# A change to a kernel

A Trainium2 kernel in raw Bass. Each change is traced through the code before it is run; then its result is given, and at the end why.

## The inputs

From the reference program:

~~~python
kernel_name = 'mk_gnn_preln_d1_gnn_r8_2a8192'
~~~

The reference program's inputs, by name, type and shape:

~~~text
x: float32 [12500, 256]
src: int32 [200000]
dst: int32 [200000]
edge_attr_32: float32 [200000, 32]
L0_gnn_W0: float32 [256, 256]
L0_gnn_a_src0: float32 [4, 64]
L0_gnn_a_dst0: float32 [4, 64]
L0_gnn_b0: float32 [256]
L0_gnn_W1: float32 [256, 256]
L0_gnn_a_src1: float32 [4, 64]
L0_gnn_a_dst1: float32 [4, 64]
L0_gnn_b1: float32 [256]
~~~

## The kernel

This version passes the check below. Parts that the changes do not touch are left out, as marked.

~~~python
from contextlib import ExitStack
import concourse.bass as bass
from concourse import mybir
ALU = mybir.AluOpType
ACT = mybir.ActivationFunctionType
AX = mybir.AxisListType
F32 = mybir.dt.float32
BF16 = mybir.dt.bfloat16
I32 = mybir.dt.int32
I16 = mybir.dt.int16
P = 128
BIG = 1.0e30
def wide(ap, axis, n):
    shape = list(ap.shape)
    return ap.unsqueeze(axis).broadcast_to(shape[:axis] + [n] + shape[axis:])
def two_layer_graph_attention(nc, x, src, dst, edge_attr, W0, a_src0, a_dst0, b0, W1, a_src1, a_dst1, b1, out):
    N, D = x.shape
    E = src.shape[0]
    H, C = a_src0.shape
    HC = H * C
    HW = C + 2
    ROW = H * HW
    KC = D // P
    SLOTS = 14
    CH = SLOTS * P
    CHUNKS = -(-E // CH)
    FULL = E // CH
    TAIL = E - FULL * CH
    NB = 4
    STEPS = -(-(CHUNKS + N // P) // (2 * NB)) * (2 * NB)
    HALF_STEPS = STEPS // 2
    CAP = 20000.0
    LEAST = 1.0e-30
    PARTS = [(0, 4), (4, 7), (7, 10), (10, SLOTS)]
    DVE_PARTS = 3
    QUARTERS = 4
    assert CHUNKS == FULL + 1 and CHUNKS % NB == 0 and CHUNKS < P and D == HC and KC == 2 and N < CAP
    GROUP = 4
    GROUPS = N // (GROUP * P)
    REST = N - GROUPS * GROUP * P
    XB = 4
    TURNS = GROUPS // XB
    assert GROUPS % XB == 0 and P < REST <= 2 * P
    with ExitStack() as ctx:
        def sb(name, shape, dt=F32):
            return ctx.enter_context(nc.sbuf_tensor(name, shape, dt))
        def sem(name):
            return ctx.enter_context(nc.semaphore(name))
        def dram(name, shape, dt):
            return nc.dram_tensor(name, shape, dt, kind="Internal").ap()
        table = [dram("table0", [N, ROW], F32), dram("table1", [N, ROW], F32)]
        E_DST, E_FIRST, E_LAST, E_TURN, E_SRC = range(5)
        edges = dram("edges", [CHUNKS + 1, P, 5 * SLOTS], F32)
        dst_row = dram("dst_row", [CHUNKS + 1, CH], I16)
        M_A, M_B, M_X, M_Y = range(4)
        marks = dram("marks", [CHUNKS + 1, 4 * P], F32)
        bank = [ctx.enter_context(nc.psum_tensor(f"bank{i}", [P, 512], F32)) for i in range(8)]
# ... lines 58 to 60 left out
        own_part = bank[6][:, HC:2 * HC].rearrange("p (h c) -> p h c", h=H)
        rows_all = sb("rows_all", [P, NB, SLOTS, ROW])
        G = [rows_all[:, u] for u in range(NB)]
        G4 = [g.rearrange("p t (h c) -> p t h c", h=H) for g in G]
        CR = CHUNKS + 1
# ... lines 66 to 80 left out
        w_ext = sb("w_ext", [P, 2, KC, ROW])
# ... lines 82 to 100 left out
        nth = sb("nth", [HALF_STEPS, 2])
        until = sb("until", [HALF_STEPS, 2])
        F_BASE, F_HEIR, F_CHUNK = range(3)
        field = sb("field", [HALF_STEPS, 3, 2])
        steps = sb("steps", [P, 3, 2 * STEPS])
        T_CHUNK, T_BASE = range(2)
# ... lines 107 to 119 left out
        edge = [sb(f"edge{u}", [P, 5, SLOTS]) for u in range(NB)]
# ... lines 121 to 128 left out
        SQ = 32
        QUADS = P // SQ
        logit_p = sb("logit_p", [P, QUADS * (P + SQ)], BF16)
        part = [logit_p[:].rearrange("p (q w) -> p q w", q=QUADS)[:, :, j * 2 * H:(j + 1) * 2 * H].rearrange("p q (k h) -> p q k h", h=H) for j in range(3)]
        node_logit = sb("node_logit", [P, SLOTS * SQ])
        logit_r = sb("logit_r", [P, 2, H])
        PITCH = SLOTS + 1
# ... lines 136 to 140 left out
        RP = P + 3
# ... lines 142 to 154 left out
        edge_max = sb("edge_max", [P, H])
        node_z = sb("node_z", [P, 3, H])
        node_l = sb("node_l", [P, 3, H])
        node_d = sb("node_d", [P, 2, H])
        no_old = sb("no_old", [P, H])
        old_max = sb("old_max", [P, H])
        least_max = sb("least_max", [P, H])
        share = sb("share", [P, 2, H])
        old_part = sb("old_part", [P, H, C + 1])
        total = sb("total", [P, H, HW])
        weight = sb("weight", [P, H])
        inv = sb("inv", [P, H])
        summed = sb("summed", [P, H, C])
        mean_o = sb("mean_o", [P, HC])
        heir = sb("heir", [P, P])
        no_heir = sb("no_heir", [P, 1])
        act_o = [sb(f"act_o{k}", [P, D]) for k in range(2)]
        act_oT = sb("act_oT", [P, KC, P])
        row1 = sb("row1", [P, ROW])
        y_out = [sb(f"y_out{k}", [P, D]) for k in range(2)]
        pad_ready, const_ready, cast_ready = sem("pad_ready"), sem("const_ready"), sem("cast_ready")
        w_landed, a_landed, bias_landed = sem("w_landed"), sem("a_landed"), sem("bias_landed")
        dst_landed, src_landed, base_landed = sem("dst_landed"), sem("src_landed"), sem("base_landed")
        base_ready, bases_done = sem("base_ready"), sem("bases_done")
        edges_ready, edges_stored = sem("edges_ready"), sem("edges_stored")
        bases_read, w_ext_ready = sem("bases_read"), sem("w_ext_ready")
        prep_step, edge_step = sem("prep_step"), sem("edge_step")
        steps_ready, fields_ready, fields_done = sem("steps_ready"), sem("fields_ready"), sem("fields_done")
        gathers_begun, aggr_begun, loads_begun = sem("gathers_begun"), sem("aggr_begun"), sem("loads_begun")
# ... lines 184 to 211 left out
        block = ctx.enter_context(nc.Block())
        def group_rows(ap, q, size):
            return ap[bass.ds(q * (GROUP * P), size * P), :].rearrange("(t p) c -> p t c", p=P)
        class Group:
            def __init__(self, i, j):
                self.i, self.j = i, j
                self.q = i * XB + j
                self.xb, self.turn = j % XB, i + j // XB
                self.b, self.n = j % 2, i * (XB // 2) + j // 2
                self.last = isinstance(self.q, int) and self.q == GROUPS
                self.sizes = LAST if self.last else WHOLE
        class Step:
            def __init__(self, eng, L, r, rounds_, u, counts):
                self.L, self.u, self.r = L, u % NB, r
                self.eng, self.counts, self.at = eng, counts, u
                self.i = r + L * (rounds_ + 1) + u // NB if L else r + u // NB
                self.k = self.i * NB + self.u
                self.half = u % 2
            def done(self, back):
                at = self.at + NB + 1 - back
                if at not in self.counts:
                    value = self.k + (NB + 1 - back)
                    self.counts[at] = value if isinstance(value, int) else self.eng.snap(value)
                return self.counts[at]
            def landed(self, each):
                return self.i * each + each
        ROLES = 5
        assert ROLES == NB + 1
        def pipeline(eng, body):
            rounds_ = eng.value_load(rounds[0:1, 0:1], min_val=CHUNKS // NB - 1, max_val=STEPS // NB - 1)
            for L in range(2):
                def run(r, first, counts, n=ROLES, skip=0):
                    body(*[None if j < skip or j >= n else Step(eng, L, r, rounds_, first + j, counts) for j in range(ROLES)])
                counts = {}
                for j in range(ROLES - 1):
                    run(0, j + 1 - ROLES, counts, skip=ROLES - 1 - j)
                with eng.Fori(0, rounds_) as r:
                    counts = {}
                    for j in range(NB):
                        run(r, j, counts)
                counts = {}
                for j in range(NB):
                    run(rounds_, j, counts, n=NB - j)
        CONSTS, ALL_CONSTS = 9, 17
        WHOLE, LAST = [P] * GROUP, [P, REST - P]
        @block.sync
        def _(sp):
            for one in from_one:
                for each in one:
                    nc.sync.sem_inc(each, 1)
            for L, W in enumerate((W0, W1)):
                sp.dma_start(w_in[:, L], W.rearrange("(k p) c -> p k c", p=P)).then_inc(w_landed, 16)
# ... lines 264 to 266 left out
            def load_group(g):
                if not g.last:
                    sp.dma_start(xg[g.xb][:], group_rows(x, g.q, GROUP)).then_inc(x_landed[g.xb], 16)
                else:
                    r = GROUPS * GROUP * P
                    sp.dma_start(xg[g.xb][:, 0, :], x[r:r + P, :]).then_inc(x_landed[g.xb], 16)
                    sp.dma_start(xg[g.xb][0:g.sizes[1], 1, :], x[r + P:N, :]).then_inc(x_landed[g.xb], 16)
# ... lines 274 to 276 left out
            sp.dma_start(dst_c[96:FULL, :], dst[96 * CH:FULL * CH].rearrange("(c e) -> c e", e=CH)).then_inc(dst_landed, 16)
            sp.dma_start(dst_c[FULL:CHUNKS, 0:TAIL], dst[FULL * CH:E].rearrange("(c e) -> c e", c=1)).then_inc(dst_landed, 16)
            sp.dma_start(before_i[1:CHUNKS, :], dst[0:FULL * CH].rearrange("(c e) -> c e", e=CH)[:, CH - 1:CH],
                         allow_slow_non_contiguous=True).then_inc(dst_landed, 16)
# ... lines 281 to 327 left out
        def _(pool):
            step = [0]
            def link(ins):
                step[0] += 1
                ins.then_inc(const_ready, 1)
                pool.wait_ge(const_ready, step[0])
# ... lines 334 to 362 left out
            def then(ins):
                done[0] += 1
                ins.then_inc(edge_step, 1)
                pool.wait_ge(edge_step, done[0])
# ... lines 367 to 376 left out
            for f in (E_FIRST, E_LAST, E_TURN):
                then(nc.gpsimd.tensor_scalar(e[:, :, f, :], e[:, :, f, :], BIG, 1.0, ALU.mult, ALU.mult))
            pool.wait_ge(src_landed, 16 * 3)
            then(nc.gpsimd.tensor_copy(e[:, :, E_SRC, :].bitcast(I32), src_c.rearrange("c (p t) -> c p t", t=SLOTS)))
            nc.gpsimd.tensor_copy(before_f[:], before_i[:]).then_inc(edges_ready, 1)
            pool.wait_ge(edges_ready, 1)
            then(nc.gpsimd.tensor_scalar(cap_c.rearrange("c (t p) -> c t p", p=P), d.rearrange("c p t -> c t p"), CAP, 0.0, ALU.min, ALU.max))
            then(nc.gpsimd.tensor_copy(row_c[:], cap_c))
# ... lines 385 to 393 left out
            nc.gpsimd.tensor_scalar(m[:], m[:], BIG, 1.0, ALU.mult, ALU.mult).then_inc(edges_ready, 1)
            pool.wait_ge(edges_ready, 2)
            whole = edges_c.rearrange("c p f t -> c (p f t)")
            for ap, of in ((edges.rearrange("c p w -> c (p w)"), whole), (dst_row, row_c[:]), (marks, marks_c[:].rearrange("c k g -> c (k g)"))):
                pool.dma_start(ap[0:CHUNKS, :], of[0:CHUNKS, :]).then_inc(edges_stored, 16)
                pool.dma_start(ap[CHUNKS:CR, :], of[CHUNKS:CR, :]).then_inc(edges_stored, 16)
            pool.wait_ge(steps_ready, 1)
            pool.wait_ge(edges_stored, 16 * 6)
            rounds_ = pool.value_load(rounds[0:1, 0:1], min_val=CHUNKS // NB - 1, max_val=STEPS // NB - 1)
            for L in range(2):
                if L == 0:
                    pool.wait_ge(rows_stored[0], 16 * (GROUPS // 2 + 2))
                    pool.wait_ge(rows_stored[1], 16 * (GROUPS // 2))
                else:
                    pool.wait_ge(stored, (rounds_ + 1) * (16 * NB) + 16)
                    nc.gpsimd.sem_inc(gathers_begun, 1)
                with nc.gpsimd.Fori(0, rounds_ + 1) as r:
                    counts = {}
                    for u in range(NB):
                        t = Step(pool, L, r, rounds_, u, counts)
                        pool.wait_ge(s["sum_done"], t.done(3))
                        pool.wait_ge(s["edge_landed"][u], t.landed(16))
                        nc.gpsimd.sem_inc(gathers_begun, 1)
                        index = edge[u][:, E_SRC, :].bitcast(I32)
                        for j in range(SLOTS):
                            nc.gpsimd.indirect_dma_start(
                                out=G[u][:, j, :], out_offset=None, in_=table[L][0:N, :],
                                in_offset=bass.IndirectOffsetOnAxis(ap=index[:, j:j + 1], axis=0)).then_inc(s["landed"][u], 16)
        @block.scalar
        def _(act):
            for L, (a_s, a_d) in enumerate(((a_src0, a_dst0), (a_src1, a_dst1))):
                for k, a in enumerate((a_s, a_d)):
                    act.dma_start(a_b[:, L, k, :], a.rearrange("h c -> (h c)").partition_broadcast(P)).then_inc(a_landed, 16)
            act.wait_ge(pad_ready, 3)
            act.dma_start(src_c[0:96, :], src[0:96 * CH].rearrange("(c e) -> c e", e=CH)).then_inc(src_landed, 16)
            act.dma_start(src_c[96:FULL, :], src[96 * CH:FULL * CH].rearrange("(c e) -> c e", e=CH)).then_inc(src_landed, 16)
            act.dma_start(src_c[FULL:CHUNKS, 0:TAIL], src[FULL * CH:E].rearrange("(c e) -> c e", c=1)).then_inc(src_landed, 16)
            act.wait_ge(const_ready, 4)
            def norm_group(g):
# ... lines 433 to 439 left out
                for t, r in enumerate(g.sizes):
                    nc.scalar.activation(hn[g.b][0:r, t, :], xg[g.xb][0:r, t, :], ACT.Relu,
                                         bias=shift[g.b][0:r, t:t + 1], scale=rstd[g.b][0:r, t:t + 1]).then_inc(normed[g.b], 1)
            def move_rows(g):
                if not isinstance(g.n, int) or g.n > 0:
                    act.wait_ge(rows_stored[g.b], g.n * 16)
                for t, r in enumerate(g.sizes):
                    act.wait_ge(rows_done[t % 2], g.n * GROUP + g.b * GROUP // 2 + t // 2 + 1 + 1)
                    nc.scalar.activation(row0[g.b][0:r, t, :], bank[3 + t][0:r, 0:ROW], ACT.Identity).then_inc(rows_copied[g.b], 1)
            def store_group(g):
                act.wait_ge(rows_copied[g.b], g.n * GROUP + len(g.sizes) + 1)
                if not g.last:
                    act.dma_start(group_rows(table[0], g.q, GROUP), row0[g.b][:]).then_inc(rows_stored[g.b], 16)
                else:
                    r = GROUPS * GROUP * P
                    act.dma_start(table[0][r:r + P, :], row0[g.b][:, 0, :]).then_inc(rows_stored[g.b], 16)
                    act.dma_start(table[0][r + P:N, :], row0[g.b][0:g.sizes[1], 1, :]).then_inc(rows_stored[g.b], 16)
            norm_group(Group(0, 0))
            for j in range(XB):
# ... lines 459 to 472 left out
            act.wait_ge(steps_ready, 1)
            def weigh_last(t):
                t0, t1 = PARTS[DVE_PARTS]
                act.wait_ge(s["wcol_ready"], t.done(0))
                for j in range(t0, t1):
                    for h in range(H):
                        last = nc.scalar.activation(G4[t.u][:, j, h, 0:C], G4[t.u][:, j, h, 0:C], ACT.Copy,
                                                    scale=G4[t.u][:, j, h, C:C + 1])
                last.then_inc(s["act_weighted"], 1)
            def move_actT(t):
                if t.L == 0:
                    act.wait_ge(s["actT_done"], t.done(0))
                    nc.scalar.activation(act_oT[:], bank[6][:, 0:KC * P].rearrange("c (k n) -> c k n", n=P),
                                         ACT.Copy).then_inc(s["actT_copied"], 1)
            def shares(t):
                act.wait_ge(s["node_d_ready"], t.done(0))
                nc.scalar.activation(share[:], node_d[:], ACT.Exp).then_inc(s["share_ready"], 1)
                act.wait_ge(s["share_ready"], t.done(0))
                for h in range(H):
                    last = nc.scalar.activation(old_part[:, h, :], bank[5][:, h * HW:h * HW + C + 1], ACT.Copy, scale=share[:, 1, h:h + 1])
                last.then_inc(s["old_part_ready"], 1)
                for h in range(H):
                    last = nc.scalar.activation(own_part[:, h, :], self_row[t.u][:, h * HW:h * HW + C], ACT.Copy, scale=share[:, 0, h:h + 1])
                last.then_inc(s["own_part_ready"], 1)
            def exponentials(t):
                act.wait_ge(s["fall_ready"], t.done(0))
                nc.scalar.activation(edge_w.rearrange("p (t h) -> p h t", h=H), fall[:], ACT.Exp).then_inc(s["w_ready"], 1)
                act.wait_ge(s["w_ready"], t.done(0))
                nc.scalar.activation(G4[t.u][:, :, :, C], edge_w.rearrange("p (t h) -> p t h", h=H), ACT.Copy).then_inc(s["wcol_ready"], 1)
            def gelu(t):
                act.wait_ge(s["mean_ready"], t.done(0))
                nc.scalar.activation(act_o[t.half][:], mean_o[:], ACT.Gelu).then_inc(s["act_ready"], 1)
            def store(t):
                base = act.value_load(steps_i[0:1, T_BASE, bass.ds(t.k, 1)], min_val=0, max_val=N - P)
                if t.L == 0:
                    act.wait_ge(s["row_done"], t.done(0))
                    act.wait_ge(stored, t.k * 16 + 16)
                    nc.scalar.activation(row1[:], bank[7][:, 0:ROW], ACT.Copy).then_inc(s["row_copied"], 1)
                    act.wait_ge(s["row_copied"], t.done(0))
                    nc.scalar.sem_inc(stores_begun, 1)
                    act.dma_start(table[1][bass.ds(base, P), :], row1[:]).then_inc(stored, 16)
                else:
                    act.wait_ge(s["y_ready"], t.r * NB + t.at + 5)
                    act.wait_ge(stored, t.k * 16 + 16)
                    nc.scalar.sem_inc(stores_begun, 1)
                    act.dma_start(out[bass.ds(base, P), :], y_out[t.half][:]).then_inc(stored, 16)
            def act_body(stored_, finished, weighed, landed, known_):
                if weighed:
                    exponentials(weighed)
                if stored_:
                    move_actT(stored_)
                if weighed:
                    weigh_last(weighed)
                if finished:
                    shares(finished)
                if stored_:
                    store(stored_)
                if finished:
                    gelu(finished)
            pipeline(nc.scalar, act_body)
        @block.vector
        def _(dve):
            step = [0]
            def link(ins):
                step[0] += 1
                ins.then_inc(prep_step, 1)
                dve.wait_ge(prep_step, step[0])
            dve.wait_ge(const_ready, CONSTS)
            nc.vector.tensor_copy(iota_f[:], iota_i[:])
# ... lines 542 to 545 left out
            dve.wait_ge(bases_done, 1)
            nc.vector.tensor_copy(bases[:], bank[5][:, 0:CR]).then_inc(bases_read, 1)
            def extend_weights(L):
                wx = w_ext[:, L].rearrange("p k (h c) -> p k h c", h=H)
                for k in range(KC):
                    nc.vector.tensor_copy(wx[:, k, :, 0:C], w_in[:, L, k].rearrange("p (h c) -> p h c", h=H))
                for a in range(2):
                    link(nc.vector.tensor_tensor(w_a[:, a], w_in[:, L], wide(a_b[:, L, a], 1, KC), ALU.mult))
                for a in range(2):
                    last = nc.vector.tensor_reduce(wx[:, :, :, C + a], w_a[:, a].rearrange("p k (h c) -> p k h c", h=H), AX.X, ALU.add)
                return last
# ... lines 557 to 559 left out
            def find_gaps():
                dve.wait_ge(bases_read, 1)
                dve.wait_ge(cast_ready, 1)
                link(nc.vector.tensor_tensor(gap[:], bases[:, 1:CR], bases[:, 0:CHUNKS], ALU.subtract))
                link(nc.vector.tensor_copy(gap_i[:], gap[:]))
                link(nc.vector.tensor_scalar(gap_i[:], gap_i[:], 7, None, ALU.arith_shift_right))
            def find_windows():
                link(nc.vector.tensor_copy(windows[:], gap_i[:]))
                link(nc.vector.tensor_scalar(windows[:], windows[:], 1.0, None, ALU.add))
                link(nc.vector.tensor_tensor_scan(upto[:], windows[:], windows[:], 0.0, ALU.add, ALU.bypass))
                link(nc.vector.tensor_tensor(prior[:], upto[:], windows[:], ALU.subtract))
# ... lines 571 to 573 left out
            def find_chunks():
                link(nc.vector.tensor_tensor(few, wide(upto[0:hs, :], 1, 2), wide(step_no[0:hs, :], 2, CHUNKS), ALU.is_le))
                link(nc.vector.tensor_reduce(chunk_of[:], few, AX.X, ALU.add))
                link(nc.vector.tensor_tensor(pick[:], wide(iota_f[0:hs, 0:CR], 1, 2), wide(chunk_of[:], 2, CR), ALU.is_equal))
                link(nc.vector.tensor_reduce(inside[:], few, AX.X, ALU.add))
            def find_nths():
                link(nc.vector.tensor_tensor(some, few, wide(prior[0:hs, :], 1, 2), ALU.mult))
                link(nc.vector.tensor_reduce(nth[:], some, AX.X, ALU.add))
                link(nc.vector.tensor_tensor(nth[:], step_no[0:hs, :], nth[:], ALU.subtract))
                link(nc.vector.tensor_tensor(nth[:], nth[:], inside[:], ALU.mult))
            def find_ends():
                link(nc.vector.tensor_tensor(some, few, wide(bases[0:hs, 1:CR], 1, 2), ALU.mult))
                link(nc.vector.tensor_reduce(until[:], some, AX.X, ALU.add))
                link(nc.vector.tensor_tensor(picked[:], pick[:], wide(bases[0:hs, :], 1, 2), ALU.mult))
                link(nc.vector.tensor_reduce(field[:, F_BASE, :], picked[:], AX.X, ALU.add))
# ... lines 589 to 598 left out
            def count_rounds():
                link(nc.vector.tensor_scalar(quads_f[:], upto[:, CHUNKS - 1:CHUNKS], float(NB - 1), None, ALU.add))
                link(nc.vector.tensor_copy(quads_i[:], quads_f[:]))
                link(nc.vector.tensor_scalar(quads_i[:], quads_i[:], NB.bit_length() - 1, None, ALU.arith_shift_right))
                link(nc.vector.tensor_copy(quads_f[:], quads_i[:]))
                link(nc.vector.tensor_scalar(quads_f[:], quads_f[:], -1.0, None, ALU.add))
                link(nc.vector.tensor_copy(rounds[:], quads_f[:]))
            def spread_steps(L):
                dve.wait_ge(fields_done, 1)
                dve.wait_ge(const_ready, ALL_CONSTS)
                rounds_ = dve.value_load(rounds[0:1, 0:1], min_val=CHUNKS // NB - 1, max_val=STEPS // NB - 1)
                for f in range(3):
                    row = bank[7 * (1 - f // 2)][:, (f % 2) * STEPS:(f % 2 + 1) * STEPS]
                    to = steps[:, f, 0:STEPS] if L == 0 else steps[:, f, bass.ds((rounds_ + 1) * NB, STEPS)]
                    link(nc.vector.tensor_copy(to, row))
            def spread_integers(L):
                rounds_ = dve.value_load(rounds[0:1, 0:1], min_val=CHUNKS // NB - 1, max_val=STEPS // NB - 1)
                for row, f in ((T_CHUNK, F_CHUNK), (T_BASE, F_BASE)):
                    at = bass.ds(rounds_ * NB + NB, STEPS) if L else slice(0, STEPS)
                    link(nc.vector.tensor_copy(steps_i[:, row, at], steps[:, f, at]))
                return nc.vector.tensor_copy(steps[:, F_HEIR, bass.ds(rounds_ * NB + NB - 1, 1)], no_heir[:])
# ... lines 620 to 629 left out
            def scales_group(g):
                dve.wait_ge(sdev_done[g.b], g.n + 1)
                m = len(g.sizes)
                nc.vector.reciprocal(rstd[g.b][:, 0:m], sdev[g.b][:, 0:m]).then_inc(rstd_done[g.b], 1)
                dve.wait_ge(rstd_done[g.b], g.n + 1)
                nc.vector.scalar_tensor_tensor(out=shift[g.b][:, 0:m], in0=mv[g.b][:, 0:m, 0], scalar=-1.0,
                                               in1=rstd[g.b][:, 0:m], op0=ALU.mult, op1=ALU.mult).then_inc(shift_done[g.b], 1)
            def copy_tile(g, t):
                k = t % 2
                done = g.n * GROUP + g.b * GROUP // 2 + t // 2
                dve.wait_ge(rows_done[k], done + 1)
                dve.wait_ge(hnT_done[k], done + 1 + 1)
                nc.vector.tensor_copy(hnT[k][:, :, 0:g.sizes[t]],
                                      bank[1 + k][:, 0:KC * P].rearrange("c (k n) -> c k n", n=P)[:, :, 0:g.sizes[t]]
                                      ).then_inc(hnT_copied[k], 1)
            def between(g, after):
                copy_tile(g, 0)
                stats_group(after)
                copy_tile(g, 1)
                scales_group(after)
                for t in range(2, GROUP):
                    copy_tile(g, t)
            stats_group(Group(0, 0))
            scales_group(Group(0, 0))
            LIST = TURNS - 3
# ... lines 655 to 687 left out
            def logits_of(u):
                return self_row[u][:].rearrange("p (h c) -> p c h", h=H)[:, C:HW, :]
            def one_hots_of_nodes(t):
                dve.wait_ge(s["edge_landed"][t.u], t.landed(16))
                nc.vector.tensor_scalar(node[:], node_f[:], steps[:, F_BASE, bass.ds(t.k, 1)], None, ALU.add).then_inc(s["node_ready"], 1)
                nc.vector.tensor_copy(turn[:, 0:H * PITCH].rearrange("p (h t) -> p h t", t=PITCH)[:, :, 1:SLOTS],
                                      wide(edge[t.u][:, E_TURN, 1:SLOTS], 1, H)).then_inc(s["turn_ready"], 1)
                dve.wait_ge(s["carry_ready"], t.done(1))
                nc.vector.tensor_copy(runs[:, 0:1], runs[:, P:P + 1]).then_inc(s["prior_ready"], 1)
                dve.wait_ge(s["dst_landed"][t.half], (t.i * 2 + t.u // 2) * 16 + 16)
                dve.wait_ge(s["node_ready"], t.done(0))
                flat = onehotT[t.half][:].rearrange("d t e -> d (t e)")
                for n in range(QUARTERS):
                    of = slice(n * CH // QUARTERS, (n + 1) * CH // QUARTERS)
                    last = nc.vector.tensor_scalar(flat[:, of], dst_b[t.half][:, of], node[:, 0:1], None, ALU.is_equal)
                last.then_inc(s["onehotT_ready"], 1)
            def logit_parts(t):
                of = logits_of(t.u)
                dve.wait_ge(s["self_landed"][t.u], t.landed(16))
                nc.vector.tensor_copy(part[0], wide(of, 1, QUADS)).then_inc(s["part0_ready"], 1)
                dve.wait_ge(s["part0_ready"], t.done(0))
                nc.vector.tensor_tensor(logit_r[:], of, part[0][:, 0], ALU.subtract).then_inc(s["rest_ready"], 1)
                dve.wait_ge(s["rest_ready"], t.done(0))
                nc.vector.tensor_copy(part[1], wide(logit_r[:], 1, QUADS)).then_inc(s["part1_ready"], 1)
                dve.wait_ge(s["part1_ready"], t.done(0))
                nc.vector.tensor_tensor(part[2], wide(logit_r[:], 1, QUADS), part[1], ALU.subtract).then_inc(s["parts_ready"], 1)
            def weigh(t, nth):
                t0, t1 = PARTS[nth]
                if nth == 0:
                    dve.wait_ge(s["wcol_ready"], t.done(0))
                    nc.vector.tensor_tensor(G4[t.u][:, :, :, C + 1].rearrange("p t h -> p h t"), edge_w.rearrange("p (t h) -> p h t", h=H),
                                            value[:, 1, :, 0:SLOTS], ALU.mult).then_inc(s["wmax_ready"], 1)
                rows = G[t.u][:, t0:t1, :].rearrange("p t (h c) -> p (t h) c", h=H)
                nc.vector.tensor_tensor(rows[:, :, 0:C], rows[:, :, 0:C], wide(edge_w[:, t0 * H:t1 * H], 2, C), ALU.mult
                                        ).then_inc(s["weighted"][nth], 1)
            def take_values(t):
                dve.wait_ge(s["landed"][t.u], t.landed(16 * SLOTS))
                nc.vector.tensor_copy(value[:, 0, :, 0:SLOTS], G4[t.u][:, :, :, C].rearrange("p t h -> p h t")).then_inc(s["value_ready"], 1)
            def scan_runs(t):
                flat = value[:, 0].rearrange("p h t -> p (h t)")
                size = H * PITCH
                dve.wait_ge(s["value_ready"], t.done(0))
                nc.vector.tensor_tensor_scan(ahead[:].rearrange("p h t -> p (h t)"), turn[:, 0:size], flat, 0.0, ALU.add, ALU.max
                                             ).then_inc(s["ahead_ready"], 1)
                nc.vector.tensor_tensor_scan(behind[:].rearrange("p h t -> p (h t)")[:, ::-1], turn[:, 1:size + 1][:, ::-1], flat[:, ::-1],
                                             0.0, ALU.add, ALU.max).then_inc(s["behind_ready"], 1)
            def one_hots_of_edges(t):
                nc.vector.tensor_scalar(dloc[:], edge[t.u][:, E_DST, :], steps[:, F_BASE, bass.ds(t.k, 1)], None, ALU.subtract
                                        ).then_inc(s["dloc_ready"], 1)
                dve.wait_ge(s["dloc_ready"], t.done(0))
                nc.vector.tensor_tensor(onehot[t.half][:], wide(numbers, 1, SLOTS), wide(dloc[:], 2, P), ALU.is_equal
                                        ).then_inc(s["onehot_ready"], 1)
            def run_maxima(t):
                dve.wait_ge(s["behind_ready"], t.done(0))
                nc.vector.tensor_tensor(run_max[:], ahead[:], behind[:], ALU.max).then_inc(s["run_ready"], 1)
            def scan_partitions(t):
                dve.wait_ge(s["mark_landed"][t.u], t.landed(16))
                dve.wait_ge(s["rowT_done"], t.done(0))
                nc.vector.tensor_tensor_scan(runs[:, 1:P + 1], mark[t.u][:, M_A, :], bank[1][0:H, 0:P], runs[:, 0:1], ALU.add, ALU.max
                                             ).then_inc(s["a_ready"], 1)
                nc.vector.tensor_tensor_scan(runs[:, RP - 1:RP - 1 + P][:, ::-1], mark[t.u][:, M_B, ::-1], bank[1][0:H, P:2 * P][:, ::-1],
                                             -BIG, ALU.add, ALU.max).then_inc(s["b_ready"], 1)
                dve.wait_ge(s["b_ready"], t.done(0))
                nc.vector.tensor_tensor(carry[:], runs[:].rearrange("h (k g) -> h k g", k=2)[:, :, 0:P], mark[t.u][:, M_X:M_Y + 1, :], ALU.add
                                        ).then_inc(s["carry_ready"], 1)
            def node_shares(t):
                S = bank[3 + t.half][:, 0:ROW].rearrange("p (h c) -> p h c", h=H)
                own = logits_of(t.u)
                old = bank[5][:, 0:ROW].rearrange("p (h c) -> p h c", h=H)
                dve.wait_ge(s["old_done"], t.done(0))
                nc.vector.tensor_scalar(no_old[:], old[:, :, C], 0.0, -BIG, ALU.is_le, ALU.mult).then_inc(s["no_old_ready"], 1)
                dve.wait_ge(s["sum_done"], t.done(0))
                nc.vector.tensor_scalar(weight_1[:], S[:, :, C], LEAST, None, ALU.max).then_inc(s["weight1_ready"], 1)
                dve.wait_ge(s["no_old_ready"], t.done(0))
                nc.vector.tensor_tensor(old_max[:], old[:, :, C + 1], no_old[:], ALU.add).then_inc(s["old_max_ready"], 1)
                dve.wait_ge(s["weight1_ready"], t.done(0))
                nc.vector.reciprocal(weight_r[:], weight_1[:]).then_inc(s["weightr_ready"], 1)
                nc.vector.tensor_scalar(absent[:], S[:, :, C], LEAST, -BIG, ALU.is_lt, ALU.mult).then_inc(s["absent_ready"], 1)
                dve.wait_ge(s["weightr_ready"], t.done(0))
                nc.vector.tensor_tensor(mean_max[:], S[:, :, C + 1], weight_r[:], ALU.mult).then_inc(s["mmax_ready"], 1)
                dve.wait_ge(s["old_max_ready"], t.done(0))
                nc.vector.tensor_tensor(least_max[:], old_max[:], own[:, 0], ALU.max).then_inc(s["least_max_ready"], 1)
                dve.wait_ge(s["mmax_ready"], t.done(0))
                nc.vector.tensor_tensor(edge_max[:], mean_max[:], absent[:], ALU.add).then_inc(s["emax_ready"], 1)
                nc.vector.tensor_tensor(node_z[:, 0], own[:, 0], own[:, 1], ALU.add).then_inc(s["self_z_ready"], 1)
                dve.wait_ge(s["emax_ready"], t.done(0))
                nc.vector.tensor_tensor(total[:, :, C + 1], edge_max[:], least_max[:], ALU.max).then_inc(s["total_max_ready"], 1)
                nc.vector.tensor_tensor(node_z[:, 1], old_max[:], own[:, 1], ALU.add).then_inc(s["old_z_ready"], 1)
                dve.wait_ge(s["total_max_ready"], t.done(0))
                nc.vector.tensor_tensor(node_z[:, 2], total[:, :, C + 1], own[:, 1], ALU.add).then_inc(s["max_z_ready"], 1)
                dve.wait_ge(s["max_z_ready"], t.done(0))
                nc.vector.scalar_tensor_tensor(out=node_l[:], in0=node_z[:], scalar=0.2, in1=node_z[:], op0=ALU.mult, op1=ALU.max
                                               ).then_inc(s["node_l_ready"], 1)
                dve.wait_ge(s["node_l_ready"], t.done(0))
                nc.vector.tensor_tensor(node_d[:], node_l[:, 0:2], node_l[:, 2:3].broadcast_to([P, 2, H]), ALU.subtract).then_inc(s["node_d_ready"], 1)
            def logits_of_edges(t):
                dve.wait_ge(s["ad_done"], t.done(0))
                nc.vector.transpose(node_logit[:], bank[0][:, 0:SLOTS * SQ]).then_inc(s["adT_ready"], 1)
                dve.wait_ge(s["adT_ready"], t.done(0))
                nc.vector.tensor_reduce(of_node[:].rearrange("p k h t -> p (k h) t"),
                                        node_logit[:].rearrange("p (t c) -> p t c", c=SQ)[:, :, 0:6 * H].rearrange("p t (q a) -> p a t q", a=2 * H),
                                        AX.X, ALU.add).then_inc(s["of_node_ready"], 1)
                dve.wait_ge(s["of_node_ready"], t.done(0))
                nc.vector.tensor_tensor(known[:], run_max[:, :, 0:SLOTS], of_node[:, 0], ALU.max).then_inc(s["known_ready"], 1)
            def falls(t):
                dve.wait_ge(s["carryT_done"], t.done(0))
                nc.vector.tensor_tensor(reach[:], wide(edge[t.u][:, E_FIRST:E_LAST + 1, :], 2, H),
                                        wide(carries.rearrange("p (k h) -> p k h", k=2), 3, SLOTS), ALU.add
                                        ).then_inc(s["reach_ready"], 1)
                dve.wait_ge(s["reach_ready"], t.done(0))
                nc.vector.tensor_tensor(reached[:], reach[:, 0], reach[:, 1], ALU.max).then_inc(s["reached_ready"], 1)
                dve.wait_ge(s["reached_ready"], t.done(0))
                nc.vector.tensor_tensor(value[:, 1, :, 0:SLOTS], reached[:], known[:], ALU.max).then_inc(s["max_ready"], 1)
                dve.wait_ge(s["max_ready"], t.done(0))
                nc.vector.tensor_tensor(pre[:], value[:, :, :, 0:SLOTS], wide(of_node[:, 1], 1, 2), ALU.add).then_inc(s["pre_ready"], 1)
                dve.wait_ge(s["pre_ready"], t.done(0))
                nc.vector.scalar_tensor_tensor(out=logit[:], in0=pre[:], scalar=0.2, in1=pre[:], op0=ALU.mult, op1=ALU.max
                                               ).then_inc(s["logit_ready"], 1)
                dve.wait_ge(s["logit_ready"], t.done(0))
                nc.vector.tensor_tensor(fall[:], logit[:, 0], logit[:, 1], ALU.subtract).then_inc(s["fall_ready"], 1)
            def node_totals(t):
                S = bank[3 + t.half][:, 0:ROW].rearrange("p (h c) -> p h c", h=H)
                dve.wait_ge(s["old_part_ready"], t.done(0))
                nc.vector.tensor_tensor(total[:, :, 0:C + 1], old_part[:], S[:, :, 0:C + 1], ALU.add).then_inc(s["total_ready"], 1)
                nc.vector.tensor_scalar(heir[:], iota_f[:], steps[:, F_HEIR, bass.ds(t.k, 1)], node_f[:, 0:1], ALU.add, ALU.is_equal).then_inc(s["heir_ready"], 1)
            def node_means(t):
                dve.wait_ge(s["total_ready"], t.done(0))
                nc.vector.tensor_tensor(weight[:], total[:, :, C], share[:, 0], ALU.add).then_inc(s["weight_ready"], 1)
                dve.wait_ge(s["own_part_ready"], t.done(0))
                nc.vector.tensor_tensor(summed[:], total[:, :, 0:C], own_part[:], ALU.add).then_inc(s["summed_ready"], 1)
                dve.wait_ge(s["weight_ready"], t.done(0))
                nc.vector.reciprocal(inv[:], weight[:]).then_inc(s["inv_ready"], 1)
                dve.wait_ge(s["inv_ready"], t.done(0))
                dve.wait_ge(s["act_ready"], t.done(1))
                for h in range(H):
                    last = nc.vector.scalar_tensor_tensor(out=mean_o[:, h * C:(h + 1) * C], in0=summed[:, h, :], scalar=inv[:, h:h + 1],
                                                          in1=bias[:, t.L, h * C:(h + 1) * C], op0=ALU.mult, op1=ALU.add)
                last.then_inc(s["mean_ready"], 1)
            def residual(t):
                if t.L == 1:
                    dve.wait_ge(s["x2_landed"][t.u], t.r * 16 + (t.at // NB) * 16 + 16)
                    dve.wait_ge(s["act_ready"], t.done(0))
                    dve.wait_ge(stored, t.k * 16)
                    nc.vector.tensor_tensor(y_out[t.half][:], act_o[t.half][:], x_row[t.u][:], ALU.add).then_inc(s["y_ready"], 1)
            def dve_body(stored_, finished, weighed, landed, known_):
                if weighed:
# ... lines 834 to 841 left out
                if landed:
                    scan_partitions(landed)
                if finished:
                    node_shares(finished)
                if landed:
                    one_hots_of_edges(landed)
                    logits_of_edges(landed)
                if finished:
                    node_totals(finished)
                    node_means(finished)
                if known_:
                    one_hots_of_nodes(known_)
                    logit_parts(known_)
                if finished:
                    residual(finished)
            pipeline(nc.vector, dve_body)
        @block.tensor
        def _(pe):
            pe.wait_ge(const_ready, CONSTS)
            pe.wait_ge(base_ready, 1)
            nc.tensor.matmul(bank[5][:, 0:CR], ones[0:1, :], base_f[:], start=True, stop=True).then_inc(bases_done, 1)
            def spread_fields():
                pe.wait_ge(fields_ready, 1)
                for f in range(3):
                    for j in range(2):
                        at = (f % 2) * STEPS + j * HALF_STEPS
                        last = nc.tensor.matmul(bank[7 * (1 - f // 2)][:, at:at + HALF_STEPS], field[:, f, j:j + 1].broadcast_to([HALF_STEPS, P]),
                                                ident[0:HALF_STEPS, 0:HALF_STEPS], start=True, stop=True)
                last.then_inc(fields_done, 1)
            def transpose_tile(g, t):
                k, r = t % 2, g.sizes[t]
                pe.wait_ge(hnT_copied[k], g.n * GROUP + g.b * GROUP // 2 + t // 2 + 1)
                pe.wait_ge(normed[g.b], g.n * GROUP + t + 1 + 1)
                for j in range(KC):
                    last = nc.tensor.transpose(bank[1 + k][:, j * P:j * P + r], hn[g.b][0:r, t, j * P:(j + 1) * P], ident[0:r, 0:r])
                last.then_inc(hnT_done[k], 1)
# ... lines 878 to 888 left out
            def dense_group(g, after):
                for t in range(len(g.sizes)):
                    if t + 1 < len(g.sizes):
                        transpose_tile(g, t + 1)
                    elif after:
                        transpose_tile(after, 0)
                    tile_rows(g, t)
# ... lines 896 to 904 left out
            dense_group(Group(TURNS, 0), None)
            pe.wait_ge(rows_copied[0], GROUPS // 2 * GROUP + len(LAST) + 1)
            pe.wait_ge(rows_copied[1], GROUPS // 2 * GROUP + 1)
            pe.wait_ge(steps_ready, 1)
            def logits_to_edges(t):
                pe.wait_ge(s["parts_ready"], t.done(0))
                of = onehotT[t.half][:].rearrange("d t (q i) -> d q t i", q=QUADS)
                for q in range(QUADS):
                    last = nc.tensor.matmul(bank[0][:, 0:SLOTS * SQ], logit_p[:, q * P:(q + 1) * P], of[:, q], start=(q == 0), stop=(q == QUADS - 1))
                last.then_inc(s["ad_done"], 1)
            def ends_to_rows(t):
                pe.wait_ge(s["behind_ready"], t.done(0))
                nc.tensor.transpose(bank[1][0:H, 0:P], ahead[:, :, SLOTS - 1], ident[:])
                nc.tensor.transpose(bank[1][0:H, P:2 * P], behind[:, :, 0], ident[:]).then_inc(s["rowT_done"], 1)
            def carries_back(t):
                pe.wait_ge(s["carry_ready"], t.done(0))
                nc.tensor.sem_inc(carries_begun, 1)
                nc.tensor.transpose(carries[:, 0:H], carry[:, 0, :], ident[0:H, 0:H])
                nc.tensor.transpose(carries[:, H:2 * H], carry[:, 1, :], ident[0:H, 0:H]).then_inc(s["carryT_done"], 1)
            def sum_up(t, part):
                t0, t1 = PARTS[part]
                pe.wait_ge(s["act_weighted"] if part == DVE_PARTS else s["weighted"][part], t.done(0))
                for j in range(t0, t1):
                    last = nc.tensor.matmul(bank[3 + t.half][:, 0:ROW], onehot[t.half][:, j, :], G[t.u][:, j, :],
                                            start=(j == 0), stop=(j == SLOTS - 1))
                if part == DVE_PARTS:
                    last.then_inc(s["sum_done"], 1)
            def hand_over(t):
                pe.wait_ge(s["heir_ready"], t.done(1))
                nc.tensor.matmul(bank[5][:, 0:ROW], heir[:], total[:].rearrange("p h c -> p (h c)"), start=True, stop=True
                                 ).then_inc(s["old_done"], 1)
            def transpose_act(t):
                if t.L == 0:
                    pe.wait_ge(s["act_ready"], t.done(0))
                    for j in range(KC):
                        last = nc.tensor.transpose(bank[6][:, j * P:(j + 1) * P], act_o[t.half][:, j * P:(j + 1) * P], ident[:])
                    last.then_inc(s["actT_done"], 1)
            def next_rows(t):
                if t.L == 0:
                    pe.wait_ge(s["actT_copied"], t.done(0))
                    for j in range(KC):
                        last = nc.tensor.matmul(bank[7][:, 0:ROW], act_oT[:, j, :], w_ext[:, 1, j, :],
                                                start=(j == 0), stop=(j == KC - 1))
                    last.then_inc(s["row_done"], 1)
            def pe_body(stored_, finished, weighed, landed, known_):
                if stored_:
                    transpose_act(stored_)
                if landed:
                    ends_to_rows(landed)
                if finished:
                    hand_over(finished)
                if weighed:
                    sum_up(weighed, 0)
                if stored_:
                    next_rows(stored_)
                if weighed:
                    sum_up(weighed, 1)
                if landed:
                    carries_back(landed)
                if weighed:
                    sum_up(weighed, 2)
                    sum_up(weighed, 3)
                if known_:
                    logits_to_edges(known_)
            pipeline(nc.tensor, pe_body)
_INS = ["x", "src", "dst", "edge_attr_32", "L0_gnn_W0", "L0_gnn_a_src0", "L0_gnn_a_dst0", "L0_gnn_b0",
        "L0_gnn_W1", "L0_gnn_a_src1", "L0_gnn_a_dst1", "L0_gnn_b1"]
_OUTS = [((12500, 256), "float32")]
def kernel(**inputs):
    import numpy as _np
    import concourse.bacc as _bacc
    from concourse import mybir as _mybir
    from concourse.bass_utils import run_bass_kernel_spmd as _run
    nc = _bacc.Bacc("TRN2", target_bir_lowering=False, num_devices=1)
    arrays, args = {}, []
    for name in _INS:
        a = _np.ascontiguousarray(inputs[name])
        arrays[f"in_{name}_dram"] = a
        args.append(nc.dram_tensor(f"in_{name}_dram", a.shape, _mybir.dt.from_np(a.dtype), kind="ExternalInput").ap())
    for i, (shape, dtype) in enumerate(_OUTS):
        dt = _mybir.dt.from_np(_np.dtype(dtype))
        args.append(nc.dram_tensor(f"out_{i}_dram", shape, dt, kind="ExternalOutput").ap())
# ... lines 987 to 991 left out
~~~

## The check

Each version is built for the chip and then run in the instruction-level simulator with its race detector on. The run must end, and the outputs must be finite and agree with the reference within bounds. A version can fail by a data race, a semaphore race, a deadlock, NaN or inf, wrong values, a read of memory that it has not written, or a refusal by the build. The simulator fills memory that was never written with NaN and refuses most reads of bytes that still belong to an earlier tile. The race detector takes semaphore waits and drains, with what follows from them, as order. Queue order serves between TensorE's matmuls and transposes, except in the row-tile case below; on another engine it does not order a compute instruction's write after an earlier compute instruction's read, whatever the distance. It also counts as data races, when nothing orders them, two engines on one PSUM bank and 32-partition quadrant, reads included; two matmuls from different row tiles of one tiling mode into one bank and quadrant; and two Pool instructions in which different Q7 cores both read or both write the same 16 partitions, the cores being counted from each operand's start partition. A wait on an engine's compute instruction covers its earlier compute instructions. Most reads of SBUF or PSUM bytes last written under another tensor's name are refused, padding included.

## Change 1, to the kernel above

~~~diff
--- before.py
+++ after.py
@@ -29,6 +29,7 @@
     NB = 4
     STEPS = -(-(CHUNKS + N // P) // (2 * NB)) * (2 * NB)
     HALF_STEPS = STEPS // 2
+    LAST_ROWS = -(-TAIL // (16 * SLOTS)) * 16
     CAP = 20000.0
     LEAST = 1.0e-30
     PARTS = [(0, 4), (4, 7), (7, 10), (10, SLOTS)]
@@ -161,6 +162,7 @@
         least_max = sb("least_max", [P, H])
         share = sb("share", [P, 2, H])
         old_part = sb("old_part", [P, H, C + 1])
+        own_last = sb("own_last", [P, H, C])
         total = sb("total", [P, H, HW])
         weight = sb("weight", [P, H])
         inv = sb("inv", [P, H])
@@ -237,7 +239,7 @@
                 return self.i * each + each
         ROLES = 5
         assert ROLES == NB + 1
-        def pipeline(eng, body):
+        def pipeline(eng, body, ending):
             rounds_ = eng.value_load(rounds[0:1, 0:1], min_val=CHUNKS // NB - 1, max_val=STEPS // NB - 1)
             for L in range(2):
                 def run(r, first, counts, n=ROLES, skip=0):
@@ -250,8 +252,7 @@
                     for j in range(NB):
                         run(r, j, counts)
                 counts = {}
-                for j in range(NB):
-                    run(rounds_, j, counts, n=NB - j)
+                ending(*[Step(eng, L, rounds_, rounds_, j, counts) for j in range(NB)])
         CONSTS, ALL_CONSTS = 9, 17
         WHOLE, LAST = [P] * GROUP, [P, REST - P]
         @block.sync
@@ -407,18 +408,23 @@
                 else:
                     pool.wait_ge(stored, (rounds_ + 1) * (16 * NB) + 16)
                     nc.gpsimd.sem_inc(gathers_begun, 1)
-                with nc.gpsimd.Fori(0, rounds_ + 1) as r:
+                def gather_step(t, rows):
+                    u = t.u
+                    pool.wait_ge(s["sum_done"], t.done(3))
+                    pool.wait_ge(s["edge_landed"][u], t.landed(16))
+                    nc.gpsimd.sem_inc(gathers_begun, 1)
+                    index = edge[u][:, E_SRC, :].bitcast(I32)
+                    for j in range(SLOTS):
+                        nc.gpsimd.indirect_dma_start(
+                            out=G[u][0:rows, j, :], out_offset=None, in_=table[L][0:N, :],
+                            in_offset=bass.IndirectOffsetOnAxis(ap=index[0:rows, j:j + 1], axis=0)).then_inc(s["landed"][u], 16)
+                with nc.gpsimd.Fori(0, rounds_) as r:
                     counts = {}
                     for u in range(NB):
-                        t = Step(pool, L, r, rounds_, u, counts)
-                        pool.wait_ge(s["sum_done"], t.done(3))
-                        pool.wait_ge(s["edge_landed"][u], t.landed(16))
-                        nc.gpsimd.sem_inc(gathers_begun, 1)
-                        index = edge[u][:, E_SRC, :].bitcast(I32)
-                        for j in range(SLOTS):
-                            nc.gpsimd.indirect_dma_start(
-                                out=G[u][:, j, :], out_offset=None, in_=table[L][0:N, :],
-                                in_offset=bass.IndirectOffsetOnAxis(ap=index[:, j:j + 1], axis=0)).then_inc(s["landed"][u], 16)
+                        gather_step(Step(pool, L, r, rounds_, u, counts), P)
+                counts = {}
+                for u in range(NB):
+                    gather_step(Step(pool, L, rounds_, rounds_, u, counts), P if u < NB - 1 else LAST_ROWS)
         @block.scalar
         def _(act):
             for L, (a_s, a_d) in enumerate(((a_src0, a_dst0), (a_src1, a_dst1))):
@@ -484,7 +490,7 @@
                     act.wait_ge(s["actT_done"], t.done(0))
                     nc.scalar.activation(act_oT[:], bank[6][:, 0:KC * P].rearrange("c (k n) -> c k n", n=P),
                                          ACT.Copy).then_inc(s["actT_copied"], 1)
-            def shares(t):
+            def shares(t, own):
                 act.wait_ge(s["node_d_ready"], t.done(0))
                 nc.scalar.activation(share[:], node_d[:], ACT.Exp).then_inc(s["share_ready"], 1)
                 act.wait_ge(s["share_ready"], t.done(0))
@@ -492,7 +498,7 @@
                     last = nc.scalar.activation(old_part[:, h, :], bank[5][:, h * HW:h * HW + C + 1], ACT.Copy, scale=share[:, 1, h:h + 1])
                 last.then_inc(s["old_part_ready"], 1)
                 for h in range(H):
-                    last = nc.scalar.activation(own_part[:, h, :], self_row[t.u][:, h * HW:h * HW + C], ACT.Copy, scale=share[:, 0, h:h + 1])
+                    last = nc.scalar.activation(own[:, h, :], self_row[t.u][:, h * HW:h * HW + C], ACT.Copy, scale=share[:, 0, h:h + 1])
                 last.then_inc(s["own_part_ready"], 1)
             def exponentials(t):
                 act.wait_ge(s["fall_ready"], t.done(0))
@@ -524,12 +530,31 @@
                 if weighed:
                     weigh_last(weighed)
                 if finished:
-                    shares(finished)
+                    shares(finished, own_part)
                 if stored_:
                     store(stored_)
                 if finished:
                     gelu(finished)
-            pipeline(nc.scalar, act_body)
+            def act_ending(a, b, c, d):
+                exponentials(c)
+                move_actT(a)
+                weigh_last(c)
+                shares(b, own_last)
+                store(a)
+                exponentials(d)
+                weigh_last(d)
+                shares(c, own_last)
+                gelu(b)
+                move_actT(b)
+                shares(d, own_last)
+                gelu(c)
+                store(b)
+                move_actT(c)
+                gelu(d)
+                store(c)
+                move_actT(d)
+                store(d)
+            pipeline(nc.scalar, act_body, act_ending)
         @block.vector
         def _(dve):
             step = [0]
@@ -810,13 +835,14 @@
                 dve.wait_ge(s["old_part_ready"], t.done(0))
                 nc.vector.tensor_tensor(total[:, :, 0:C + 1], old_part[:], S[:, :, 0:C + 1], ALU.add).then_inc(s["total_ready"], 1)
                 nc.vector.tensor_scalar(heir[:], iota_f[:], steps[:, F_HEIR, bass.ds(t.k, 1)], node_f[:, 0:1], ALU.add, ALU.is_equal).then_inc(s["heir_ready"], 1)
-            def node_means(t):
+            def node_sums(t, own):
                 dve.wait_ge(s["total_ready"], t.done(0))
                 nc.vector.tensor_tensor(weight[:], total[:, :, C], share[:, 0], ALU.add).then_inc(s["weight_ready"], 1)
                 dve.wait_ge(s["own_part_ready"], t.done(0))
-                nc.vector.tensor_tensor(summed[:], total[:, :, 0:C], own_part[:], ALU.add).then_inc(s["summed_ready"], 1)
+                nc.vector.tensor_tensor(summed[:], total[:, :, 0:C], own[:], ALU.add).then_inc(s["summed_ready"], 1)
                 dve.wait_ge(s["weight_ready"], t.done(0))
                 nc.vector.reciprocal(inv[:], weight[:]).then_inc(s["inv_ready"], 1)
+            def node_means(t):
                 dve.wait_ge(s["inv_ready"], t.done(0))
                 dve.wait_ge(s["act_ready"], t.done(1))
                 for h in range(H):
@@ -848,13 +874,43 @@
                     logits_of_edges(landed)
                 if finished:
                     node_totals(finished)
+                    node_sums(finished, own_part)
                     node_means(finished)
                 if known_:
                     one_hots_of_nodes(known_)
                     logit_parts(known_)
                 if finished:
                     residual(finished)
-            pipeline(nc.vector, dve_body)
+            def dve_ending(a, b, c, d):
+                falls(c)
+                take_values(d)
+                scan_runs(d)
+                run_maxima(d)
+                for nth in range(DVE_PARTS):
+                    weigh(c, nth)
+                scan_partitions(d)
+                node_shares(b)
+                one_hots_of_edges(d)
+                logits_of_edges(d)
+                node_totals(b)
+                falls(d)
+                node_sums(b, own_last)
+                node_means(b)
+                weigh(d, 0)
+                node_shares(c)
+                weigh(d, 1)
+                weigh(d, 2)
+                node_totals(c)
+                node_sums(c, own_last)
+                node_shares(d)
+                residual(b)
+                node_means(c)
+                node_totals(d)
+                node_sums(d, own_last)
+                residual(c)
+                node_means(d)
+                residual(d)
+            pipeline(nc.vector, dve_body, dve_ending)
         @block.tensor
         def _(pe):
             pe.wait_ge(const_ready, CONSTS)
@@ -966,7 +1022,27 @@
                     sum_up(weighed, 3)
                 if known_:
                     logits_to_edges(known_)
-            pipeline(nc.tensor, pe_body)
+            def pe_ending(a, b, c, d):
+                transpose_act(a)
+                ends_to_rows(d)
+                hand_over(b)
+                sum_up(c, 0)
+                next_rows(a)
+                sum_up(c, 1)
+                carries_back(d)
+                sum_up(c, 2)
+                sum_up(c, 3)
+                hand_over(c)
+                for part in range(len(PARTS)):
+                    sum_up(d, part)
+                hand_over(d)
+                transpose_act(b)
+                next_rows(b)
+                transpose_act(c)
+                next_rows(c)
+                transpose_act(d)
+                next_rows(d)
+            pipeline(nc.tensor, pe_body, pe_ending)
 _INS = ["x", "src", "dst", "edge_attr_32", "L0_gnn_W0", "L0_gnn_a_src0", "L0_gnn_a_dst0", "L0_gnn_b0",
         "L0_gnn_W1", "L0_gnn_a_src1", "L0_gnn_a_dst1", "L0_gnn_b1"]
 _OUTS = [((12500, 256), "float32")]
~~~

### Trace

1. The diff, hunk by hunk.
 - `LAST_ROWS` is a new constant: the rows gathered for the very last step.
 - `own_last` is a new SBUF tensor [P, H, C].
 - `pipeline` takes `ending`, and its last four drained runs become `ending(a, b, c, d)`.
 - The Pool gather loop runs `rounds_` trips, and four steps are unrolled after it. The last of them covers only rows `0:LAST_ROWS` of `G[3]`.
 - `shares` takes its destination as a parameter.
 - `act_ending`, `dve_ending` and `pe_ending` replace the drain order. `node_means` is split into `node_sums` and `node_means`.
 - Among those touched are banks 3 to 7, the bank or buffer of `edge_w` and `carries` (left out), `share`, `old_part`, `total`, `heir`, `summed`, `inv`, `mean_o`, `act_o`, `act_oT` and `y_out`.

2. Do the steps carry the same numbers? The old run 0 had stored=a, finished=b, weighed=c, landed=d. Run 1 had b, c, d, run 2 had c, d, and run 3 had d. The new `Step(eng, L, rounds_, rounds_, j, counts)` gives at=j and k=4i+j, as before. `done(0)`=k+5 and `done(1)`=k+4, the latter being the previous step's `done(0)`. Role by role, a gets stored; b gets finished and stored; c gets weighed, finished and stored; d gets all four. All three endings issue exactly these, so every counter ends at its old value. Part of `dve_body` is left out; whether those lines hold more than the falls, scans and weighing is not judged.

3. Gather size. `LAST_ROWS = ceil(TAIL/224)*16`. The edges lie as `c (p t)` with t=14, so real edges fill ceil(TAIL/14) rows, never more than `LAST_ROWS`. With E=200000 as an example, TAIL=1088, 78 rows are real and 80 are gathered. The assert `CHUNKS == FULL + 1` makes TAIL positive and below 1792, so the size lies between 16 and 128. Is d always the tail chunk? It is the last step of a count rounded up to four, so it is the last chunk or the padding chunk. Neither has real edges above that row.

4. What is in rows 80 to 127 of `G[3]`? `G[3]` was gathered in full in every trip of `Fori(0, rounds_)`, with at least 27 trips, then weighted. The bytes are finite and under the same name `rows_all`. `take_values` reads an old weight there as a logit. `falls` subtracts a maximum that includes the value itself, so the exponent is at most 0. The padding edges' one-hot rows are zero, and 0 times finite adds nothing. The run marks separate padding from real destinations, as they must for padding inside row 77. Finite and harmless. Ordering of the rewrites: DVE waits `landed`, whose DMAs follow Pool's wait on `sum_done` of a, so PE's reads from the previous round are done.

5. Count on `landed`: 14 DMAs of 16 each, unchanged. The Trainium skill says a software-generated DMA posts all 16 whatever its shape. `t.landed(16 * SLOTS)` is met.

6. Does sum_up(d) hit bank 4 while DVE reads b there? half(b)=half(d)=1. PE issues `hand_over(c)` first, which waits `heir_ready` of b, issued after `total_ready` of b. The DVE reads of bank 4 for b are covered. c uses bank 3, and `hand_over(b)` protects a.

7. Bank 5: `hand_over(c)` after `heir_ready(b)`, which follows DVE's wait on `old_part_ready(b)`; ACT and DVE reads are finished. `hand_over(d)` has the same chain through c. `heir` and `total` are rewritten by DVE only after `old_done` of the step, waited in `node_shares`.

8. `own_last`: ACT `shares(c)` rewrites it; was `node_sums(b)` done? It waits `node_d_ready(c)`, and DVE issues `node_shares(c)` after `node_sums(b)`. Closed; for d, `node_shares(d)` follows `node_sums(c)`. The same waits cover `share` and `old_part`. ACT's own earlier reads are covered, since DVE had waited `own_part_ready`. The activation operands are plain SBUF, legal.

9. DVE scratch: `summed` of d is written after `node_means(c)` reads it. Between them stands the wait on `total_ready(d)`, whose instruction was issued after those reads. `summed` of c after `node_means(b)` has the waits inside `node_shares(c)`. `total` read by `node_sums(b)` is rewritten in `node_totals(c)` behind `old_part_ready(c)`, which follows `node_d_ready(c)`. `node_d` of c is written after DVE waited `old_part_ready(b)`, so the exponential read it.

10. Early `falls(d)`: it overwrites `value[:, 1]` and `fall`. `weigh(c, 0)` read the first, and `reached_ready(d)` covers it. ACT read `fall` before `wcol_ready(c)`. `edge_w`, whose place is left out, is overwritten after `fall_ready(d)`, later than all three weighings of c on DVE. If it shares a bank with `carries`, PE's `carries_back(d)` ended before `carryT_done(d)`. Between them the accesses still alternate.

11. Banks 6 and 7, layer 0. `transpose_act(c)` waits `act_ready(c)`; ACT's `gelu(c)` comes after `move_actT(b)`, the reader of bank 6. `gelu(d)` comes after `move_actT(c)`. `own_part` in bank 6 is no longer touched here. Bank 7: `next_rows(c)` waits `actT_copied(c)`, issued after `store(b)` read the bank; d and b likewise. `act_oT` is rewritten after `actT_done`, which follows the previous `next_rows` on PE.

12. `act_o`: `gelu(c)` overwrites a's half. In layer 0 ACT had waited `actT_done(b)`, later than `transpose_act(a)`. In layer 1 `residual(a)` precedes `mean_ready(c)`. `gelu(d)` overwrites b's half; `residual(b)` is before `node_means(d)`, and layer 0 has `actT_done(c)`. `mean_o` is protected by `act_ready` at `done(1)`.

13. Deadlock, followed on all three queues. ACT reaches `exponentials(d)` after `shares(b)` and `store(a)`; DVE reaches `falls(d)` after `old_part_ready(b)`, available. `store(a)` needs `next_rows(a)`, which needs only weighted[0] of c. ACT `shares(c)` needs `sum_done(c)` and `old_done(c)`, both ahead on PE. `sum_up(d)` needs weighing 0 to 2 of d and `weigh_last(d)`, all before anything needing d's sum. ACT `move_actT(b)` waits for PE past `hand_over(d)`, which needs `heir_ready(c)`, which needs `shares(c)`, already issued. DVE `node_means(c)` needs `gelu(b)`, before that ACT wait. `residual(d)` in layer 1 needs the store of b, which needs `y_ready(b)`, issued earlier by DVE. No cycle.

14. SP's reload waits are left out. The per-step counters still rise in step order on one engine each, so no shown count is met early. `own_last` adds H*C*4 bytes, 1 KiB at HC=256; the total cannot be formed.

15. Weighing: no fault was found. The riskiest new access is sum_up(d) into bank 4 beside DVE's reads for b, closed by `pe.wait_ge(s["heir_ready"], t.done(1))` in `hand_over(c)`. The stale rows of `G[3]` are second, closed by the full gathers of earlier trips. The remaining doubt is the unseen SP waits and aliases. The forecast is a pass.

Verdict before the run: it passes the check (chance of passing: 80 in 100).

### Result

The version passed the check. It also gave the right result on a Trainium2 chip.

## Why change 1 passed

A near version failed with a data race:

~~~text
PsumBankConflict: PSUM bank conflict (core 0): PE WRITE(bank6) and the earlier DVE READ(bank6) both use PSUM bank 6, partitions 0-31, and nothing orders them: the earlier instruction is DVE instruction #6651 and engine PE is only synchronized with DVE instructions through #6649.
Prior Instruction I-4745 : DVE TensorTensor wait:S[own_part_ready]>=R[DVE_tmp_4584] out=[dt.float32@summed_set:[[256, 128], [1, 256]]] in=[dt.float32@total_set:[[264, 128], [66, 4], [1, 64]], dt.float32@bank6_set+256:[[512, 128], [1, 256]]] op=AluOpType.add  update:S[summed_ready]++1
[cut]
~~~

From that version to this one (the hunks that bear on the fault; 2 others are left out):

~~~diff
--- before.py
+++ after.py
@@ -163,4 +163,5 @@
         share = sb("share", [P, 2, H])
         old_part = sb("old_part", [P, H, C + 1])
+        own_last = sb("own_last", [P, H, C])
         total = sb("total", [P, H, HW])
         weight = sb("weight", [P, H])
@@ -488,7 +489,7 @@
                 if t.L == 0:
                     act.wait_ge(s["actT_done"], t.done(0))
-                    nc.scalar.activation(act_oT[t.half][:], bank[6][:, 0:KC * P].rearrange("c (k n) -> c k n", n=P),
+                    nc.scalar.activation(act_oT[:], bank[6][:, 0:KC * P].rearrange("c (k n) -> c k n", n=P),
                                          ACT.Copy).then_inc(s["actT_copied"], 1)
-            def shares(t):
+            def shares(t, own):
                 act.wait_ge(s["node_d_ready"], t.done(0))
                 nc.scalar.activation(share[:], node_d[:], ACT.Exp).then_inc(s["share_ready"], 1)
@@ -498,5 +499,5 @@
                 last.then_inc(s["old_part_ready"], 1)
                 for h in range(H):
-                    last = nc.scalar.activation(own_part[:, h, :], self_row[t.u][:, h * HW:h * HW + C], ACT.Copy, scale=share[:, 0, h:h + 1])
+                    last = nc.scalar.activation(own[:, h, :], self_row[t.u][:, h * HW:h * HW + C], ACT.Copy, scale=share[:, 0, h:h + 1])
                 last.then_inc(s["own_part_ready"], 1)
             def exponentials(t):
@@ -530,5 +531,5 @@
                     weigh_last(weighed)
                 if finished:
-                    shares(finished)
+                    shares(finished, own_part)
                 if stored_:
                     store(stored_)
@@ -539,18 +540,18 @@
                 move_actT(a)
                 weigh_last(c)
-                shares(b)
+                shares(b, own_last)
                 store(a)
                 exponentials(d)
                 weigh_last(d)
-                shares(c)
+                shares(c, own_last)
                 gelu(b)
                 move_actT(b)
-                shares(d)
+                shares(d, own_last)
                 gelu(c)
                 store(b)
                 move_actT(c)
                 gelu(d)
+                store(c)
                 move_actT(d)
-                store(c)
                 store(d)
             pipeline(nc.scalar, act_body, act_ending)
@@ -835,9 +836,9 @@
                 nc.vector.tensor_tensor(total[:, :, 0:C + 1], old_part[:], S[:, :, 0:C + 1], ALU.add).then_inc(s["total_ready"], 1)
                 nc.vector.tensor_scalar(heir[:], iota_f[:], steps[:, F_HEIR, bass.ds(t.k, 1)], node_f[:, 0:1], ALU.add, ALU.is_equal).then_inc(s["heir_ready"], 1)
-            def node_sums(t):
+            def node_sums(t, own):
                 dve.wait_ge(s["total_ready"], t.done(0))
                 nc.vector.tensor_tensor(weight[:], total[:, :, C], share[:, 0], ALU.add).then_inc(s["weight_ready"], 1)
                 dve.wait_ge(s["own_part_ready"], t.done(0))
-                nc.vector.tensor_tensor(summed[:], total[:, :, 0:C], own_part[:], ALU.add).then_inc(s["summed_ready"], 1)
+                nc.vector.tensor_tensor(summed[:], total[:, :, 0:C], own[:], ALU.add).then_inc(s["summed_ready"], 1)
                 dve.wait_ge(s["weight_ready"], t.done(0))
                 nc.vector.reciprocal(inv[:], weight[:]).then_inc(s["inv_ready"], 1)
@@ -874,5 +875,5 @@
                 if finished:
                     node_totals(finished)
-                    node_sums(finished)
+                    node_sums(finished, own_part)
                     node_means(finished)
                 if known_:
@@ -894,5 +895,5 @@
                 node_totals(b)
                 falls(d)
-                node_sums(b)
+                node_sums(b, own_last)
                 node_means(b)
                 weigh(d, 0)
@@ -901,12 +902,12 @@
                 weigh(d, 2)
                 node_totals(c)
-                node_sums(c)
+                node_sums(c, own_last)
                 node_shares(d)
+                residual(b)
                 node_means(c)
-                residual(b)
                 node_totals(d)
-                node_sums(d)
+                node_sums(d, own_last)
+                residual(c)
                 node_means(d)
-                residual(c)
                 residual(d)
             pipeline(nc.vector, dve_body, dve_ending)
~~~

The easiest place to break is bank 6. `own_part` is `bank[6][:, HC:2 * HC]`, and `transpose_act` writes other columns of the same bank. The rule comes from the check and the PSUM skill page: two engines on one bank and quadrant must be ordered, reads included.

The near version kept `own_part` in the ending. Its message names DVE's `summed` add reading bank 6 and a PE write synchronized only through #6649. Likely the read is `node_sums(c)` and the write `transpose_act(b)`. PE's last DVE wait is `heir_ready` of c, inside `hand_over(d)`. After that `heir` write come `weight` and then `summed`, which fits #6649 and #6651. `act_ready(b)` carries PE only to `node_d_ready` of c, which ACT waited for in `shares(c)` before `gelu(b)`, still earlier than that `heir` write.

In this version `shares(c, own_last)` and `node_sums(c, own_last)` use SBUF, so in the printed lines of the ending only the PE transposes and ACT's `move_actT` touch bank 6. `own_last` is safe to reuse: `shares(c, ...)` waits for `node_d_ready` of c, which DVE issues after `node_sums(b, own_last)`.

In the loop body, `own_part` was protected because PE transposes a step only after its `act_ready`. That follows the same step's `node_means`, issued after its `summed` add, with no later step's sums in between.

The near version also had `move_actT(d)` before `store(c)`, which left bank 7 open to `next_rows(d)` (not run). This version puts `store(c)` first.

The trace in hindsight. The forecast was right. Step 11 decides it with "`own_part` in bank 6 is no longer touched here", and step 8 orders `own_last`. Step 15 ranks bank 4 as the riskiest access, while the near run broke at bank 6.

Step 13 is false in "needs only weighted[0] of c". `next_rows(a)` also waits for `actT_copied` of a, and PE must first pass `act_ready` and `heir_ready` of a and `behind_ready` of d. All of these are available, so no cycle follows.

Steps 4 and 10 lean on left-out lines: padding destinations and marks, and the home of `edge_w` and `carries`. Step 14 leaves SP's waits open. The pass settles these for the tested inputs, and the chip run gave the right result too.

To carry over. When a drained pipeline is reordered so that one step's sums run before an earlier step's transpose, check every PSUM bank the two share, by bank and not by column. Find the last wait that carries the other engine past its read.
